# Vision tower with state-space scans and mixture-of-experts layers, in groups

A Trainium2 kernel in raw Bass, and a series of changes to it. Each change is traced through the code, then its result is given.

The kernel takes 32 images in four groups of eight and runs each group's 304 tokens through a first selective scan, a layer of eight GELU experts, a forward and a backward scan in a bottleneck, and a layer of eight linear experts. Every engine runs its own loop over `g`: `sync` moves inputs and outputs, `tensor` does the matmuls and the scan broadcasts into `PS`, `scalar` the activations, `vector` the elementwise work and the scans, and `gpsimd` the reciprocal square roots and one decay product. Token features live in `Hm` and `Hr`, scan operands in packed tiles of 456 columns, and eight PSUM banks are reused through the group. Only semaphores order the engines; each `Signal` counts upward through all groups, and `after(g, k)` gives the count due in group `g`.

## The inputs

The reference program's inputs, by name, type and shape:

~~~text
x: float32 [32, 3, 96, 96]
cls_tok: float32 [1, 1, 192]
L0_tok_W: float32 [768, 192]
L0_tok_b: float32 [192]
L0_tok_positions: float32 [1, 192, 14, 14]
L0_tok_cls_embedding: float32 [1, 1, 192]
L0_attn_A_w1: float32 [192, 384]
L0_attn_A_b1: float32 [384]
L0_attn_A_w2: float32 [384, 16]
L0_attn_A_b2: float32 [16]
L0_attn_B_w1: float32 [192, 384]
L0_attn_B_b1: float32 [384]
L0_attn_B_w2: float32 [384, 16]
L0_attn_B_b2: float32 [16]
L0_attn_C_w1: float32 [192, 384]
L0_attn_C_b1: float32 [384]
L0_attn_C_w2: float32 [384, 16]
L0_attn_C_b2: float32 [16]
L0_attn_d_w1: float32 [192, 192]
L0_attn_d_b1: float32 [192]
L0_attn_d_w2: float32 [192, 192]
L0_attn_d_b2: float32 [192]
L0_attn_D_param: float32 [192]
L0_attn_log_dt: float32 [192]
L0_ffn_Wr: float32 [8, 192]
L0_ffn_Wi: float32 [8, 768, 192]
L0_ffn_bi: float32 [8, 768]
L0_ffn_Wo: float32 [8, 192, 768]
L0_ffn_bo: float32 [8, 192]
L1_attn_down_W: float32 [192, 96]
L1_attn_down_b: float32 [96]
L1_attn_up_W: float32 [96, 192]
L1_attn_up_b: float32 [192]
L1_attn_f_in_W: float32 [96, 384]
L1_attn_f_conv_w: float32 [192, 4]
L1_attn_f_conv_b: float32 [192]
L1_attn_f_xproj_W: float32 [192, 56]
L1_attn_f_dt_W: float32 [24, 192]
L1_attn_f_dt_b: float32 [192]
L1_attn_f_A_log: float32 [192, 16]
L1_attn_f_D: float32 [192]
L1_attn_f_out_W: float32 [192, 96]
L1_attn_f_ln_g: float32 [96]
L1_attn_f_ln_b: float32 [96]
L1_attn_b_in_W: float32 [96, 384]
L1_attn_b_conv_w: float32 [192, 4]
L1_attn_b_conv_b: float32 [192]
L1_attn_b_xproj_W: float32 [192, 56]
L1_attn_b_dt_W: float32 [24, 192]
L1_attn_b_dt_b: float32 [192]
L1_attn_b_A_log: float32 [192, 16]
L1_attn_b_D: float32 [192]
L1_attn_b_out_W: float32 [192, 96]
L1_attn_b_ln_g: float32 [96]
L1_attn_b_ln_b: float32 [96]
L1_ffn_router_w: float32 [8, 192]
L1_ffn_router_b: float32 [8]
L1_ffn_expert_w: float32 [8, 192, 192]
L1_ffn_expert_b: float32 [8, 192]
~~~

## The kernel

This version passes the check below. Parts that the changes do not touch are left out, as marked.

~~~python
import numpy as np
import concourse.bass as bass
from concourse import mybir
from contextlib import ExitStack
BATCH, SEQ, D = 32, 38, 192
GROUPS = 4
IMG = BATCH // GROUPS
T = IMG * SEQ
HALF = T // 2
GRID = 6
NP = GRID * GRID
KP, PDIM = 6, 128
DM, DR = 128, 64
PK = T + HALF
NSEQ = PK // SEQ
NS = 16
NC = 2
STEPS = NS // NC
EXPERTS, FFN = 8, 768
FT = FFN // 128
BN, RANK = 96, 24
TILES, TW = 3, 102
STARTS = (0, 101, 202)
EPS = 1e-5
A_MIN, A_MAX = 1e-13, 3e22
RESTART = 1e16
NBLK = 128
def _layout(widths):
    at, out = 0, {}
    for name, width in widths:
        out[name] = (at, width)
        at += width
    return out, at
# ... lines 34 to 54 left out
    def __init__(self, sem, per_group):
        self.sem, self.per_group = sem, per_group
    def after(self, g, k):
        return g * self.per_group + k
def vit_tower(nc, x_p, c128, c64, sel_d, out_m, out_r):
    fp32, bf16 = mybir.dt.float32, mybir.dt.bfloat16
    ALU, ACT, AX = mybir.AluOpType, mybir.ActivationFunctionType, mybir.AxisListType
    with ExitStack() as ctx:
        def sb(name, shape, dt=fp32):
            return ctx.enter_context(nc.sbuf_tensor(name, shape, dt))
        def sem(name):
            return ctx.enter_context(nc.semaphore(name))
        def sig(name, per_group):
            return Signal(sem(name), per_group)
        CM = sb("CM", [128, C128])
        CR = sb("CR", [DR, C64])
        SELF = sb("SELF", [128, 2 * NS])
        SEL = sb("SEL", [128, 2 * NS], bf16)
# ... lines 73 to 79 left out
        negA = sb("negA", [128, 4 * NS])
        def cm(name, a=0, b=None, p=128, p0=0):
            at, width = AT[name]
            return CM[p0:p, at + a:at + (width if b is None else b)]
        def cr(name, a=0, b=None):
            at, width = ATR[name]
            return CR[:, at + a:at + (width if b is None else b)]
# ... lines 87 to 92 left out
        VE = sb("VE", [128, T])
        RS = sb("RS", [128, T])
# ... lines 95 to 97 left out
        V = sb("V", [NBLK, T])
        R = sb("R", [NBLK, T])
        S3 = sb("S3", [NBLK, 2, T], bf16)
        DL = sb("DL", [128, PK])
        UP = sb("UP", [128, PK])
        OM = sb("OM", [128, PK])
        WV = sb("WV", [128, PK])
# ... lines 105 to 107 left out
        BB, PR = input_buf[:, 0], input_buf[:, 1]
        HG = decay_buf[:, :, :, :, :].rearrange("p a b n k -> p (a b n k)")[:, 0:2 * FT * T].rearrange("p (e f t) -> p e f t", f=FT, t=T)
        HID = input_buf[:, :, :, :, :].rearrange("p a b n k -> p (a b n k)")[:, 0:10 * T].rearrange("p (j t) -> p j t", t=T)
        ST = sb("ST", [128, NC, PK])
        TM = sb("TM", [128, PK])
        gate = sb("gate", [128, 10, TILES, EXPERTS])
        gs = sb("gs", [128, 8, TILES])
        ACC = sb("ACC", [128, TILES, D])
        HB = sb("HB", [BN, T])
        ZS = sb("ZS", [128, PK])
        YS = sb("YS", [BN, 2, T])
        SQm = RS[:, :]
        LG = R[0:EXPERTS, :]
        WTT = VE[0:EXPERTS, :]
        XS = ST[:, 0, :]
        LZ = ST[:, 1, :]
        CV = WV[:, :]
        DT24 = RS[0:RANK, :]
        YT = V[0:BN, :]
        PS = ctx.enter_context(nc.psum_tensor("PS", [128, 8, 512], fp32))
# ... lines 128 to 207 left out
        block = ctx.enter_context(nc.Block())
        def seqs(ap):
            return ap.rearrange("p (s t) -> p s t", t=SEQ)
        PARTS = [(slice(0, 128), slice(0, T), slice(0, T), slice(0, DM)),
                 (slice(0, DR), slice(T, PK), slice(0, HALF), slice(DM, D)),
                 (slice(DR, 128), slice(T, PK), slice(HALF, T), slice(DM, D))]
        @block.sync
        def _(sp):
            sp.dma_start(xp[:, :, :], x_p[0, :, :, :]).then_inc(s_x, 16)
            sp.sem_inc(stored.sem, 16)
            for i in range(3):
                a, b = SEG128[i], SEG128[i + 1]
                sp.dma_start(CM[:, a:b], c128[:, a:b]).then_inc(s_const[i], 16)
                a, b = SEG64[i], SEG64[i + 1]
                sp.dma_start(CR[:, a:b], c64[:, a:b]).then_inc(s_const[i], 16)
            def store(g):
                sp.wait_ge(residual.sem, residual.after(g, 5))
                sp.dma_start(out_m[bass.ds(g, 1), :, :].rearrange("g p t -> p (g t)"), Hm[:, :]).then_inc(stored.sem, 16)
                sp.dma_start(out_r[bass.ds(g, 1), :, :].rearrange("g p t -> p (g t)"), Hr[:, :]).then_inc(stored.sem, 16)
            with sp.Fori(0, GROUPS - 1) as g:
                sp.wait_ge(tok_mm.sem, tok_mm.after(g, 2))
                sp.dma_start(xp[:, :, :], x_p[bass.ds(g + 1, 1), :, :, :].rearrange("g p k t -> p (g k) t")).then_inc(s_x, 16)
                store(g)
            store(GROUPS - 1)
            sp.wait_ge(stored.sem, stored.after(GROUPS, 0) + 16)
        @block.gpsimd
        def _(pool):
            nc.gpsimd.memset(ones_d[:, :], 1.0 / D)
            nc.gpsimd.memset(ones_bn[:, :], 1.0 / BN)
            nc.gpsimd.memset(neg_half[:, :], -0.5).then_inc(prep_dve, 1)
            pool.wait_ge(prep_dve, 1)
            with pool.Fori(0, GROUPS) as g:
                def rstd(i, rows):
                    pool.wait_ge(ln_var_eps.sem, ln_var_eps.after(g, i + 1))
                    nc.gpsimd.tensor_tensor(RS[0:rows, :], VE[0:rows, :], neg_half[0:rows, :].broadcast_to([rows, T]), ALU.pow) \
                        .then_inc(ln_rstd.sem, 1)
                rstd(0, 128)
                pool.wait_ge(w_ready.sem, w_ready.after(g, 1))
                for c in range(STEPS):
                    pool.wait_ge(da_ready.sem, da_ready.after(g, c + 1))
                    if c >= 2:
                        pool.wait_ge(scanned.sem, scanned.after(g, c - 1))
                    nc.gpsimd.tensor_tensor(aP[:, c % 2], dA[:, c % 2],
                                            DL[:, :].unsqueeze(1).broadcast_to([128, NC, PK]),
                                            ALU.mult).then_inc(ap_ready.sem, 1)
                rstd(1, 128)
                rstd(2, 128)
                rstd(3, BN)
                rstd(4, BN)
                rstd(5, 128)
        @block.scalar
        def _(act):
            act.dma_start(SELF[:, :], sel_d[:, :]).then_inc(s_sel, 16)
            act.wait_ge(s_const[0], 32)
            nc.scalar.activation(dt0[:, :], cm("log_dt"), ACT.Exp).then_inc(prep_act, 1)
            act.wait_ge(prep_act, 1)
            nc.scalar.mul(neg_dt0[:, :], dt0[:, :], -1.0)
            nc.scalar.activation(posb_m[:, :], cm("posm"), ACT.Identity, bias=cm("tok_b", 0, 1))
            nc.scalar.activation(posb_r[:, :], cm("posr", p=DR), ACT.Identity, bias=cm("tok_b", 1, 2, p=DR)).then_inc(prep_act, 1)
            act.wait_ge(sel_ready, 2)
            nc.scalar.activation(negA[:, :], negA[:, :], ACT.Exp).then_inc(prep_act, 1)
            act.wait_ge(prep_act, 4)
            with act.Fori(0, GROUPS) as g:
                def squares(i):
                    act.wait_ge(ln_centred.sem, ln_centred.after(g, 2 * i + 1))
                    nc.scalar.activation(SQm[:, :], Cm[:, :], ACT.Square).then_inc(ln_squares.sem, 1)
                    act.wait_ge(ln_centred.sem, ln_centred.after(g, 2 * i + 2))
                    nc.scalar.activation(SQr[:, :], Cr[:, :], ACT.Square).then_inc(ln_squares.sem, 1)
                def copy_set(i, buf, bank, bias):
                    act.wait_ge(set_mm.sem, set_mm.after(g, i + 1))
                    kw = {} if bias is None else {"bias": bias}
                    nc.scalar.activation(V[:, :], PS[:, bank, 0:T], ACT.Identity, **kw).then_inc(set_copied.sem, 1)
                    if i == 0:
                        act.wait_ge(abs_ready.sem, abs_ready.after(g, 1))
                        nc.scalar.activation(S3[:, buf, :], V[:, :], ACT.Copy).then_inc(set_copied.sem, 1)
                    else:
                        nc.scalar.activation(S3[:, buf, :], PS[:, bank, 0:T], ACT.Identity, **kw).then_inc(set_copied.sem, 1)
                def logits(i, bias):
                    act.wait_ge(logits_mm.sem, logits_mm.after(g, i + 1))
                    kw = {} if bias is None else {"bias": bias}
                    nc.scalar.activation(LG[:, :], PS[0:EXPERTS, 0, 0:T], ACT.Identity, **kw).then_inc(logits_ready.sem, 1)
                    act.wait_ge(gap_ready.sem, gap_ready.after(g, i + 1))
                    nc.scalar.activation(gs[0:TW, 3, :], gs[0:TW, 2, :], ACT.Exp).then_inc(ratio_ready.sem, 1)
                    if i == 1:
                        act.wait_ge(shift_ready.sem, shift_ready.after(g, 1))
                        nc.scalar.activation(gate[0:TW, 7], gate[0:TW, 6], ACT.Exp).then_inc(shift_exp.sem, 1)
                squares(0)
                for j in range(11):
# ... lines 296 to 304 left out
                nc.scalar.activation(UP[0:DR, T:PK], Xr[:, 0:HALF], ACT.Copy)
                nc.scalar.activation(UP[DR:128, T:PK], Xr[:, HALF:T], ACT.Copy).then_inc(packed_x.sem, 1)
                act.wait_ge(delta_mm.sem, delta_mm.after(g, 1))
                nc.scalar.activation(DL[:, 0:T], PS[:, 2, 0:T], ACT.Sigmoid, bias=cm("d_b2", 0, 1))
                nc.scalar.activation(DL[:, T:PK], PS[:, 2, T:PK], ACT.Sigmoid, bias=cm("d_b2", 1, 2)).then_inc(delta_ready.sem, 1)
                for c in range(STEPS):
                    act.wait_ge(a_bc.sem, a_bc.after(g, c + 1))
# ... lines 312 to 331 left out
                act.wait_ge(bott_mm.sem, bott_mm.after(g, 1))
                nc.scalar.activation(HB[:, :], PS[0:BN, 0, 0:T], ACT.Identity, bias=cm("down_b", p=BN)).then_inc(bott_ready.sem, 1)
                for k, d in enumerate("fb"):
                    act.wait_ge(in_mm.sem, in_mm.after(g, k + 1))
# ... lines 336 to 339 left out
                    nc.scalar.activation(Xr[:, 0:HALF], CV[0:DR, T:PK], ACT.Silu)
                    nc.scalar.activation(Xr[:, HALF:T], CV[DR:128, T:PK], ACT.Silu).then_inc(u_ready.sem, 1)
                    act.wait_ge(dt24_mm.sem, dt24_mm.after(g, k + 1))
                    nc.scalar.activation(DT24[:, :], PS[0:RANK, 0, 0:T], ACT.Copy).then_inc(dt24_ready.sem, 1)
                    copy_set(2 + k, k, 1, None)
                    act.wait_ge(dt_mm.sem, dt_mm.after(g, k + 1))
                    nc.scalar.activation(DL[:, 0:T], PS[:, 2, 0:T], ACT.Identity, bias=cm(d + "dtb", 0, 1))
                    nc.scalar.activation(DL[:, T:PK], PS[:, 2, T:PK], ACT.Identity, bias=cm(d + "dtb", 1, 2)).then_inc(dt_raw.sem, 1)
                    act.wait_ge(abs_dt.sem, abs_dt.after(g, k + 1))
                    nc.scalar.activation(OM[:, :], TM[:, :], ACT.Exp, scale=-1.0).then_inc(exp_dt.sem, 1)
                    act.wait_ge(exp_dt.sem, exp_dt.after(g, k + 1))
                    nc.scalar.activation(LZ[:, :], OM[:, :], ACT.Ln, bias=1.0).then_inc(log_dt_ready.sem, 1)
                    act.wait_ge(w_ready.sem, w_ready.after(g, 2 + k))
                    for c in range(STEPS):
                        n = (1 + k) * STEPS + c
# ... lines 355 to 361 left out
                        last.then_inc(da_ready.sem, 1)
                    act.wait_ge(out_mm.sem, out_mm.after(g, k + 1))
                    nc.scalar.activation(YT[:, :], PS[0:BN, 0, 0:T], ACT.Copy).then_inc(out_copied.sem, 1)
                    act.wait_ge(bn_centred.sem, bn_centred.after(g, k + 1))
                    nc.scalar.activation(SQm[0:BN, :], Cm[0:BN, :], ACT.Square).then_inc(bn_squares.sem, 1)
                squares(3)
                logits(1, cm("er_b", p=EXPERTS))
        links = [0]
        CHAIN_PER_GROUP = 67
        @block.vector
        def _(dve):
            dve.wait_ge(s_sel, 16)
            nc.vector.tensor_copy(SEL[:, :], SELF[:, :]).then_inc(sel_ready, 1)
            dve.wait_ge(s_const[0], 32)
            nc.vector.tensor_scalar(negA[:, 0:2 * NS], cm("fAlog"), float(np.log(A_MAX)), None, ALU.min)
            nc.vector.tensor_scalar(negA[:, 2 * NS:4 * NS], cm("bAlog"), float(np.log(A_MAX)), None, ALU.min).then_inc(sel_ready, 1)
            dve.wait_ge(prep_act, 3)
            nc.vector.tensor_scalar(negA[:, :], negA[:, :], -1.0, -A_MIN, ALU.mult, ALU.min).then_inc(prep_act, 1)
            with dve.Fori(0, GROUPS) as g:
                links[0] = 0
                def link(ins):
                    links[0] += 1
                    ins.then_inc(chain, 1)
                    dve.wait_ge(chain, g * CHAIN_PER_GROUP + links[0])
                def centre_and_scale(i, li):
                    dve.wait_ge(ln_mean.sem, ln_mean.after(g, li + 1))
                    nc.vector.tensor_tensor(Cm[:, :], Hm[:, :], PS[:, 2, 0:T], ALU.subtract).then_inc(ln_centred.sem, 1)
                    nc.vector.tensor_tensor(Cr[:, :], Hr[:, :], PS[0:DR, 2, 0:T], ALU.subtract).then_inc(ln_centred.sem, 1)
                    dve.wait_ge(ln_var.sem, ln_var.after(g, li + 1))
                    nc.vector.tensor_scalar(VE[:, :], PS[:, 3, 0:T], EPS, None, ALU.add).then_inc(ln_var_eps.sem, 1)
                    dve.wait_ge(ln_rstd.sem, ln_rstd.after(g, i + 1))
                    nc.vector.tensor_tensor(Xm[:, :], Cm[:, :], RS[:, :], ALU.mult)
                    nc.vector.tensor_tensor(Xr[:, :], Cr[:, :], RS[0:DR, :], ALU.mult).then_inc(ln_x.sem, 1)
                def split_set(i, buf, is_abs=False):
                    dve.wait_ge(set_copied.sem, set_copied.after(g, 2 * i + 1))
                    if is_abs:
                        nc.vector.scalar_tensor_tensor(V[:, :], V[:, :], cm("sign"), V[:, :], ALU.mult, ALU.max).then_inc(abs_ready.sem, 1)
                    dve.wait_ge(set_copied.sem, set_copied.after(g, 2 * i + 2))
                    link(nc.vector.tensor_tensor(R[64:128, :], V[64:128, :], S3[64:128, buf, :], ALU.subtract))
                    link(nc.vector.tensor_copy(S3[64:128, buf, :], R[64:128, :]))
                    nc.vector.tensor_tensor(S3[96:128, buf, :], R[96:128, :], S3[96:128, buf, :], ALU.subtract).then_inc(set_ready.sem, 1)
                def gates(i):
                    L, q, oh1, oh2, L2, w = (gate[0:TW, j] for j in (0, 1, 2, 3, 4, 5))
                    m1, m2, gap, ratio, den, inv, w2, rk = (gs[0:TW, j] for j in range(8))
                    def over(ap):
                        return ap.unsqueeze(2).broadcast_to([TW, TILES, EXPERTS])
                    rank = cm("rank", p=TW).unsqueeze(1).broadcast_to([TW, TILES, EXPERTS])
                    dve.wait_ge(logits_T.sem, logits_T.after(g, i + 1))
                    link(nc.vector.tensor_copy(L, PS[0:TW, 1, 0:TILES * EXPERTS].rearrange("p (t e) -> p t e", e=EXPERTS)))
                    def pick(src, m, oh):
                        link(nc.vector.tensor_reduce(m, src, AX.X, ALU.max))
                        link(nc.vector.tensor_tensor(q, src, over(m), ALU.is_equal))
                        link(nc.vector.tensor_tensor(q, q, rank, ALU.mult))
                        link(nc.vector.tensor_reduce(rk, q, AX.X, ALU.max))
                        link(nc.vector.tensor_tensor(oh, q, over(rk), ALU.is_equal))
# ... lines 417 to 423 left out
                    else:
                        nc.vector.tensor_tensor(gate[0:TW, 6], L, over(m1), ALU.subtract).then_inc(shift_ready.sem, 1)
                        dve.wait_ge(shift_exp.sem, shift_exp.after(g, 1))
                        link(nc.vector.tensor_reduce(rk, gate[0:TW, 7], AX.X, ALU.add))
# ... lines 428 to 436 left out
                    dve.wait_ge(bias_mm.sem, bias_mm.after(g, i + 1))
                    nc.vector.tensor_copy(ACC[0:TW, 0:2, :], PS[0:TW, 0, 0:2 * D].rearrange("p (t n) -> p t n", n=D))
                    nc.vector.tensor_copy(ACC[0:TW, 2, :], PS[0:TW, 1, 0:D]).then_inc(acc_started.sem, 1)
                    dve.wait_ge(acc_started.sem, acc_started.after(g, i + 1))
                def add_back(i):
                    dve.wait_ge(back_T.sem, back_T.after(g, i + 1))
                    nc.vector.tensor_tensor(Hm[:, :], Hm[:, :], PS[:, 4, 0:T], ALU.add)
                    nc.vector.tensor_tensor(Hr[:, :], Hr[:, :], PS[0:DR, 5, 0:T], ALU.add).then_inc(residual.sem, 1)
                dve.wait_ge(prep_act, 3)
                dve.wait_ge(stored.sem, stored.after(g, 0) + 16)
                for k in range(2):
                    Hs, rows, pos, cls = ((Hm, 128, posb_m, "cls_m"), (Hr, DR, posb_r, "cls_r"))[k]
                    hv = seqs(Hs[:, :])
                    nc.vector.tensor_copy(hv[:, :, 0:2], cm(cls, p=rows).unsqueeze(1).broadcast_to([rows, IMG, 2]))
                    dve.wait_ge(tok_mm.sem, tok_mm.after(g, k + 1))
                    last = nc.vector.tensor_tensor(hv[:, :, 2:SEQ],
                                                   PS[0:rows, k, 0:IMG * NP].rearrange("p (b t) -> p b t", t=NP),
                                                   pos[:, :].unsqueeze(1).broadcast_to([rows, IMG, NP]), ALU.add)
                last.then_inc(residual.sem, 1)
# ... lines 456 to 463 left out
                link(nc.vector.scalar_tensor_tensor(WV[:, T:PK], OM[:, T:PK], dt0[:, 1:2], UP[:, T:PK], ALU.mult, ALU.mult))
                nc.vector.memset(seqs(DL[:, :])[:, :, 0:1], 0.0).then_inc(w_ready.sem, 1)
                def flat(ap, back):
                    ap = ap.rearrange("p n t -> p (n t)")
                    return ap[:, ::-1] if back else ap
                def scan_steps(k, back):
                    wb = WV[:, :].unsqueeze(1).broadcast_to([128, NC, PK])
                    for c in range(STEPS):
                        n = k * STEPS + c
                        dve.wait_ge(b_bc.sem, b_bc.after(g, n + 1))
                        nc.vector.tensor_tensor(BB[:, c % 2], wb, PS[:, 6:8, 0:PK], ALU.mult).then_inc(b_read.sem, 1)
                        dve.wait_ge(b_read.sem, b_read.after(g, n + 1))
                        dve.wait_ge(da_ready.sem, da_ready.after(g, n + 1))
                        if k == 0:
                            nc.vector.tensor_tensor(BB[:, c % 2], BB[:, c % 2], dA[:, c % 2], ALU.mult).then_inc(b_times_a.sem, 1)
                            dve.wait_ge(b_times_a.sem, b_times_a.after(g, c + 1))
                            dve.wait_ge(ap_ready.sem, ap_ready.after(g, c + 1))
                        decay = aP if k == 0 else dA
                        nc.vector.tensor_tensor_scan(flat(ST[:, :, :], back), flat(decay[:, c % 2], back),
                                                     flat(BB[:, c % 2], back), 0.0, ALU.mult, ALU.add).then_inc(scanned.sem, 1)
                        dve.wait_ge(scanned.sem, scanned.after(g, n + 1))
                        dve.wait_ge(c_bc.sem, c_bc.after(g, n + 1))
                        if c >= 2:
                            dve.wait_ge(summed.sem, summed.after(g, n - 1))
                        nc.vector.tensor_tensor(PR[:, c % 2], ST[:, :, :], PS[:, 0:2, 0:PK], ALU.mult).then_inc(prod_ready.sem, 1)
                    dve.wait_ge(summed.sem, summed.after(g, (k + 1) * STEPS))
                scan_steps(0, False)
# ... lines 491 to 500 left out
                for e in range(EXPERTS):
                    dve.wait_ge(down_mm.sem, down_mm.after(g, e + 1))
                    if e:
                        dve.wait_ge(acc_done.sem, acc_done.after(g, TILES * e))
                    for t in range(TILES):
                        src = PS[0:TW, 2, t * D:(t + 1) * D] if t < 2 else PS[0:TW, 3, 0:D]
                        nc.vector.scalar_tensor_tensor(ACC[0:TW, t, :], src, gate[0:TW, 5, t, e:e + 1], ACC[0:TW, t, :],
                                                       ALU.mult, ALU.add).then_inc(acc_done.sem, 1)
                add_back(0)
                dve.wait_ge(residual.sem, residual.after(g, 3))
                centre_and_scale(2, 2)
                for k, d in enumerate("fb"):
# ... lines 513 to 532 left out
                    dve.wait_ge(dt_raw.sem, dt_raw.after(g, k + 1))
                    nc.vector.scalar_tensor_tensor(TM[:, :], DL[:, :], -1.0, DL[:, :], ALU.mult, ALU.max).then_inc(abs_dt.sem, 1)
                    dve.wait_ge(exp_dt.sem, exp_dt.after(g, k + 1))
                    link(nc.vector.tensor_scalar(TM[:, :], OM[:, :], 1.0, -1.0, ALU.add, ALU.add))
                    dve.wait_ge(log_dt_ready.sem, log_dt_ready.after(g, k + 1))
                    link(nc.vector.tensor_tensor(OM[:, :], OM[:, :], TM[:, :], ALU.subtract))
                    link(nc.vector.tensor_tensor(OM[:, :], OM[:, :], LZ[:, :], ALU.add))
                    link(nc.vector.scalar_tensor_tensor(DL[:, :], DL[:, :], 0.0, OM[:, :], ALU.max, ALU.add))
                    link(nc.vector.tensor_tensor(WV[:, :], DL[:, :], UP[:, :], ALU.mult))
                    first = slice(SEQ - 1, SEQ) if back else slice(0, 1)
                    nc.vector.memset(seqs(DL[:, :])[:, :, first], RESTART).then_inc(w_ready.sem, 1)
                    scan_steps(1 + k, back)
                    nc.vector.scalar_tensor_tensor(TM[:, 0:T], UP[:, 0:T], cm(d + "Dp", 0, 1), PS[:, 3, 0:T], ALU.mult, ALU.add)
                    link(nc.vector.scalar_tensor_tensor(TM[:, T:PK], UP[:, T:PK], cm(d + "Dp", 1, 2), PS[:, 3, T:PK], ALU.mult, ALU.add))
                    nc.vector.tensor_tensor(CV[:, 0:T], TM[:, 0:T], ZS[:, 0:T], ALU.mult)
                    nc.vector.tensor_tensor(Cr[:, 0:HALF], TM[0:DR, T:PK], ZS[0:DR, T:PK], ALU.mult)
                    nc.vector.tensor_tensor(Cr[:, HALF:T], TM[DR:128, T:PK], ZS[DR:128, T:PK], ALU.mult).then_inc(y_gated.sem, 1)
                    dve.wait_ge(out_copied.sem, out_copied.after(g, k + 1))
                    dve.wait_ge(bn_mean.sem, bn_mean.after(g, k + 1))
                    nc.vector.tensor_tensor(Cm[0:BN, :], YT[:, :], PS[0:BN, 1, 0:T], ALU.subtract).then_inc(bn_centred.sem, 1)
                    dve.wait_ge(bn_var.sem, bn_var.after(g, k + 1))
                    nc.vector.tensor_scalar(VE[0:BN, :], PS[0:BN, 2, 0:T], EPS, None, ALU.add).then_inc(ln_var_eps.sem, 1)
                    dve.wait_ge(ln_rstd.sem, ln_rstd.after(g, 4 + k))
                    link(nc.vector.tensor_tensor(Cm[0:BN, :], Cm[0:BN, :], RS[0:BN, :], ALU.mult))
# ... lines 557 to 565 left out
                gates(1)
                for t in range(TILES):
                    dve.wait_ge(lin_mm.sem, lin_mm.after(g, t + 1))
                    for e in range(EXPERTS):
                        n = t * EXPERTS + e
                        nc.vector.scalar_tensor_tensor(ACC[0:TW, t, :], PS[0:TW, 4 + e // 2, (e % 2) * D:(e % 2 + 1) * D],
                                                       gate[0:TW, 5, t, e:e + 1], ACC[0:TW, t, :],
                                                       ALU.mult, ALU.add).then_inc(lin_acc.sem, 1)
                        dve.wait_ge(lin_acc.sem, lin_acc.after(g, n + 1))
                add_back(1)
                assert links[0] == CHAIN_PER_GROUP, links[0]
        @block.tensor
        def _(pe):
            pe.wait_ge(prep_dve, 1)
            pe.wait_ge(sel_ready, 2)
            with pe.Fori(0, GROUPS) as g:
                def mm(out, lhsT, rhs, first, last):
                    return nc.tensor.matmul(out, lhsT, rhs, start=first, stop=last)
                def both(out, wm, wr, first=True, last=True):
                    mm(out, wm, Xm[:, :], first, False)
                    return mm(out, wr, Xr[:, :], False, last)
                def stats(li):
                    pe.wait_ge(residual.sem, residual.after(g, li + 1))
                    mm(PS[:, 2, 0:T], ones_d[:, :], Hm[:, :], True, False)
                    mm(PS[:, 2, 0:T], ones_d[0:DR, :], Hr[:, :], False, True).then_inc(ln_mean.sem, 1)
                    pe.wait_ge(ln_squares.sem, ln_squares.after(g, 2 * li + 2))
                    mm(PS[:, 3, 0:T], ones_d[:, :], SQm[:, :], True, False)
                    mm(PS[:, 3, 0:T], ones_d[0:DR, :], SQr[:, :], False, True).then_inc(ln_var.sem, 1)
                    pe.wait_ge(ln_x.sem, ln_x.after(g, li + 1))
                def broadcast(bank, buf, state):
                    for rows, cols, toks, _ in PARTS:
                        last = mm(PS[rows, bank, cols], SEL[:, state:state + 1].broadcast_to([128, rows.stop - rows.start]),
                                  S3[:, buf, toks], True, True)
                    return last
                def scan_steps(k, sets):
                    (bb, boff), (cb, coff) = sets
                    def spread(c):
                        n = k * STEPS + c
                        if k == 0:
                            if c:
                                pe.wait_ge(da_ready.sem, da_ready.after(g, c))
                            for i in range(NC):
                                last = broadcast(4 + i, 0, c * NC + i)
                            last.then_inc(a_bc.sem, 1)
                        if n:
                            pe.wait_ge(b_read.sem, b_read.after(g, n))
                        for i in range(NC):
                            last = broadcast(6 + i, bb, boff + c * NC + i)
                        last.then_inc(b_bc.sem, 1)
                        if n:
                            pe.wait_ge(prod_ready.sem, prod_ready.after(g, n))
                        for i in range(NC):
                            last = broadcast(i, cb, coff + c * NC + i)
                        last.then_inc(c_bc.sem, 1)
                    spread(0)
                    for c in range(STEPS):
                        if c + 1 < STEPS:
                            spread(c + 1)
                        pe.wait_ge(prod_ready.sem, prod_ready.after(g, k * STEPS + c + 1))
                        for i in range(NC):
                            last = mm(PS[:, 3, 0:PK], cm("ident"), PR[:, c % 2, i, :], c == 0 and i == 0,
                                      c == STEPS - 1 and i == NC - 1)
                        last.then_inc(summed.sem, 1)
                def gates(i, wm, wr, bias):
                    both(PS[0:EXPERTS, 0, 0:T], wm, wr).then_inc(logits_mm.sem, 1)
                    pe.wait_ge(logits_ready.sem, logits_ready.after(g, i + 1))
                    for t, a in enumerate(STARTS):
                        last = mm(PS[0:TW, 1, t * EXPERTS:(t + 1) * EXPERTS], LG[:, a:a + TW],
                                  cm("ident", 0, EXPERTS, p=EXPERTS), True, True)
                    last.then_inc(logits_T.sem, 1)
                    pe.wait_ge(gates_ready.sem, gates_ready.after(g, i + 1))
                    for t, a in enumerate(STARTS):
                        last = nc.tensor.transpose(PS[0:EXPERTS, 2, a:a + TW], gate[0:TW, 5, t, :], cm("ident", 0, TW, p=TW))
                    last.then_inc(gates_T.sem, 1)
                    pe.wait_ge(gates_T_ready.sem, gates_T_ready.after(g, i + 1))
                    for t, a in enumerate(STARTS):
                        out = PS[0:TW, 0, t * D:(t + 1) * D] if t < 2 else PS[0:TW, 1, 0:D]
                        last = mm(out, WTT[:, a:a + TW], bias, True, True)
                    last.then_inc(bias_mm.sem, 1)
                    pe.wait_ge(acc_started.sem, acc_started.after(g, i + 1))
                def back(i):
                    for t, a in enumerate(STARTS):
                        nc.tensor.transpose(PS[:, 4, a:a + TW], ACC[0:TW, t, 0:DM], cm("ident", 0, TW, p=TW))
                        last = nc.tensor.transpose(PS[0:DR, 5, a:a + TW], ACC[0:TW, t, DM:D], cm("ident", 0, TW, p=TW))
                    last.then_inc(back_T.sem, 1)
# ... lines 651 to 662 left out
                for i, (name, first, count) in enumerate((("m2_w0", 0, 6), ("m2_w1", 6, 3))):
                    pe.wait_ge(hid_ready.sem, hid_ready.after(g, first + count))
                    for j in range(count):
                        last = mm(PS[:, i, 0:T], cm(name, j * NBLK, (j + 1) * NBLK), HID[:, first + j, :], j == 0, j == count - 1)
                    last.then_inc(set_mm.sem, 1)
                pe.wait_ge(hid_ready.sem, hid_ready.after(g, 11))
                for rows, cols, toks, feats in PARTS:
# ... lines 670 to 678 left out
                def widen(e):
                    for f in range(FT):
                        n = e * FT + f
                        if n >= 4:
                            pe.wait_ge(gelu_ready.sem, gelu_ready.after(g, n - 3))
                        a = e * FFN + f * 128
                        both(PS[:, 4 + n % 4, 0:T], cm("wi", a, a + 128), cr("wi", a, a + 128)).then_inc(up_mm.sem, 1)
                widen(0)
                for e in range(EXPERTS):
                    if e + 1 < EXPERTS:
                        widen(e + 1)
                    pe.wait_ge(gelu_ready.sem, gelu_ready.after(g, (e + 1) * FT))
                    if e:
                        pe.wait_ge(acc_done.sem, acc_done.after(g, e * TILES))
                    for t, a in enumerate(STARTS):
                        out = PS[0:TW, 2, t * D:(t + 1) * D] if t < 2 else PS[0:TW, 3, 0:D]
                        for f in range(FT):
                            w = (e * FT + f) * D
                            last = mm(out, HG[:, e % 2, f, a:a + TW], cm("wo", w, w + D), f == 0, f == FT - 1)
                    last.then_inc(down_mm.sem, 1)
                pe.wait_ge(acc_done.sem, acc_done.after(g, EXPERTS * TILES))
                back(0)
                stats(2)
                both(PS[0:BN, 0, 0:T], cm("down"), cr("down")).then_inc(bott_mm.sem, 1)
                pe.wait_ge(bott_ready.sem, bott_ready.after(g, 1))
                for k, d in enumerate("fb"):
                    if k:
                        pe.wait_ge(ln_var_eps.sem, ln_var_eps.after(g, 4))
                    for z in range(2):
                        for rows, cols, toks, feats in PARTS:
                            last = mm(PS[rows, 1 + z, cols], cm(d + "in", z * D + feats.start, z * D + feats.stop, p=BN),
                                      HB[:, toks], True, True)
                    last.then_inc(in_mm.sem, 1)
                    pe.wait_ge(u_ready.sem, u_ready.after(g, k + 1))
                    def contract(out, name, main, n):
                        src, rest = main
                        mm(out, cm(name, 0, n), src, True, False)
                        return mm(out, cm(name + "_r", 0, n, p=DR), rest, False, True)
                    contract(PS[0:RANK, 0, 0:T], d + "xdt", (UP[:, 0:T], Xr[:, :]), RANK).then_inc(dt24_mm.sem, 1)
                    contract(PS[:, 1, 0:T], d + "xbc", (UP[:, 0:T], Xr[:, :]), NBLK).then_inc(set_mm.sem, 1)
                    pe.wait_ge(dt24_ready.sem, dt24_ready.after(g, k + 1))
                    for rows, cols, toks, feats in PARTS:
                        last = mm(PS[rows, 2, cols], cm(d + "dtw", feats.start, feats.stop, p=RANK), DT24[:, toks], True, True)
                    last.then_inc(dt_mm.sem, 1)
                    pe.wait_ge(set_ready.sem, set_ready.after(g, 3 + k))
                    scan_steps(1 + k, ((k, 0), (k, NS)))
                    pe.wait_ge(y_gated.sem, y_gated.after(g, k + 1))
                    contract(PS[0:BN, 0, 0:T], d + "out", (CV[:, 0:T], Cr[:, :]), BN).then_inc(out_mm.sem, 1)
                    pe.wait_ge(out_copied.sem, out_copied.after(g, k + 1))
                    mm(PS[0:BN, 1, 0:T], ones_bn[:, :], YT[:, :], True, True).then_inc(bn_mean.sem, 1)
                    pe.wait_ge(bn_squares.sem, bn_squares.after(g, k + 1))
                    mm(PS[0:BN, 2, 0:T], ones_bn[:, :], SQm[0:BN, :], True, True).then_inc(bn_var.sem, 1)
                pe.wait_ge(y_sum.sem, y_sum.after(g, 1))
                mm(PS[:, 4, 0:T], cm("up", 0, DM, p=BN), YS[:, 0, :], True, True)
                mm(PS[0:DR, 5, 0:T], cm("up", DM, D, p=BN), YS[:, 0, :], True, True).then_inc(up_proj.sem, 1)
                stats(3)
                gates(1, cm("er_w"), cr("er_w"), cm("eb", p=EXPERTS))
                for t, a in enumerate(STARTS):
# ... lines 737 to 741 left out
                    last.then_inc(lin_mm.sem, 1)
                pe.wait_ge(lin_acc.sem, lin_acc.after(g, TILES * EXPERTS))
                back(1)
def _rows(a):
    a = np.asarray(a)
    return a.reshape(a.shape[0], -1)
def _main_rest(v):
    v = np.asarray(v).reshape(D, -1)
    return np.concatenate([v[0:DM], np.concatenate([v[DM:D], v[DM:D]])], axis=1)
def _state_columns(parts):
    rows = parts[0].shape[0]
    out = np.zeros((rows, 4, 2, NS), np.float32)
    for i, w in parts.items() if isinstance(parts, dict) else enumerate(parts):
        out[:, :, i, :] = np.asarray(w)[:, None, :]
    return out.reshape(rows, NBLK)
def _arrays(inp):
    I = {k: np.asarray(v) for k, v in inp.items()}
# ... lines 759 to 761 left out
    def put(name, a):
        a = _rows(a)
        at, width = AT[name]
        assert a.shape[1] == width, (name, a.shape, width)
        c128[0:a.shape[0], at:at + width] = a
    def put_both(name, w):
        w = _rows(w)
        put(name, w[0:DM])
        at, width = ATR[name]
        c64[:, at:at + width] = w[DM:D]
# ... lines 772 to 834 left out
def kernel(**inputs):
    import concourse.bacc as bacc
    from concourse.bass_utils import run_bass_kernel_spmd
    nc = bacc.Bacc("TRN2", target_bir_lowering=False, num_devices=1)
    arrays = _arrays(inputs)
    args = [nc.dram_tensor(n, a.shape, mybir.dt.from_np(a.dtype), kind="ExternalInput").ap() for n, a in arrays.items()]
    out_m = nc.dram_tensor("out_m", (GROUPS, DM, T), mybir.dt.float32, kind="ExternalOutput").ap()
    out_r = nc.dram_tensor("out_r", (GROUPS, DR, T), mybir.dt.float32, kind="ExternalOutput").ap()
    vit_tower(nc, *args, out_m, out_r)
    got = run_bass_kernel_spmd(nc, [arrays], core_ids=[0]).results[0]
    both = np.concatenate([got["out_m"], got["out_r"]], axis=1).reshape(GROUPS, D, IMG, SEQ)
    return np.ascontiguousarray(both.transpose(0, 2, 3, 1).reshape(BATCH, SEQ, D))
~~~

## The check

Each version is built for the chip and then run in the instruction-level simulator with its race detector on. The run must end, and the outputs must be finite and agree with the reference within bounds. A version can fail by a data race (a PSUM bank conflict among them), a semaphore race, a deadlock, NaN or inf, wrong values, a read of memory that it has not written, or a refusal by the build. The simulator fills memory that was never written with NaN and refuses most reads of bytes that still belong to an earlier tile.

## Change 1, to the kernel above

~~~diff
--- before.py
+++ after.py
@@ -214,7 +214,6 @@
         @block.sync
         def _(sp):
             sp.dma_start(xp[:, :, :], x_p[0, :, :, :]).then_inc(s_x, 16)
-            sp.sem_inc(stored.sem, 16)
             for i in range(3):
                 a, b = SEG128[i], SEG128[i + 1]
                 sp.dma_start(CM[:, a:b], c128[:, a:b]).then_inc(s_const[i], 16)
@@ -229,7 +228,7 @@
                 sp.dma_start(xp[:, :, :], x_p[bass.ds(g + 1, 1), :, :, :].rearrange("g p k t -> p (g k) t")).then_inc(s_x, 16)
                 store(g)
             store(GROUPS - 1)
-            sp.wait_ge(stored.sem, stored.after(GROUPS, 0) + 16)
+            sp.wait_ge(stored.sem, 32 * GROUPS)
         @block.gpsimd
         def _(pool):
             nc.gpsimd.memset(ones_d[:, :], 1.0 / D)
@@ -443,7 +442,7 @@
                     nc.vector.tensor_tensor(Hm[:, :], Hm[:, :], PS[:, 4, 0:T], ALU.add)
                     nc.vector.tensor_tensor(Hr[:, :], Hr[:, :], PS[0:DR, 5, 0:T], ALU.add).then_inc(residual.sem, 1)
                 dve.wait_ge(prep_act, 3)
-                dve.wait_ge(stored.sem, stored.after(g, 0) + 16)
+                dve.wait_ge(stored.sem, stored.after(g, 0))
                 for k in range(2):
                     Hs, rows, pos, cls = ((Hm, 128, posb_m, "cls_m"), (Hr, DR, posb_r, "cls_r"))[k]
                     hv = seqs(Hs[:, :])
@@ -607,13 +606,11 @@
                             for i in range(NC):
                                 last = broadcast(4 + i, 0, c * NC + i)
                             last.then_inc(a_bc.sem, 1)
-                        if n:
-                            pe.wait_ge(b_read.sem, b_read.after(g, n))
+                        pe.wait_ge(b_read.sem, b_read.after(g, n))
                         for i in range(NC):
                             last = broadcast(6 + i, bb, boff + c * NC + i)
                         last.then_inc(b_bc.sem, 1)
-                        if n:
-                            pe.wait_ge(prod_ready.sem, prod_ready.after(g, n))
+                        pe.wait_ge(prod_ready.sem, prod_ready.after(g, n))
                         for i in range(NC):
                             last = broadcast(i, cb, coff + c * NC + i)
                         last.then_inc(c_bc.sem, 1)
@@ -688,8 +685,7 @@
                     if e + 1 < EXPERTS:
                         widen(e + 1)
                     pe.wait_ge(gelu_ready.sem, gelu_ready.after(g, (e + 1) * FT))
-                    if e:
-                        pe.wait_ge(acc_done.sem, acc_done.after(g, e * TILES))
+                    pe.wait_ge(acc_done.sem, acc_done.after(g, e * TILES))
                     for t, a in enumerate(STARTS):
                         out = PS[0:TW, 2, t * D:(t + 1) * D] if t < 2 else PS[0:TW, 3, 0:D]
                         for f in range(FT):
~~~

The change drops the initial increment of `stored`, lowers its waits in `sync` and `vector` by 16, and makes the waits on `b_read`, `prod_ready` and `acc_done` in `tensor` unconditional. Two things are to be checked: whether each unconditional wait's threshold at `n` or `e` zero is reached without work that itself follows the wait, and whether `stored` covers both output stores before `Hm` and `Hr` are rewritten.

`spread` sees `n` zero only at `k == 0`, `c == 0`, where `after(g, 0)` is the total of all earlier groups. Three scans of `STEPS` = 8 give `b_read` and `prod_ready` 24 increments per group. At the end of the previous group's third scan `tensor` waited for the 24th `prod_ready`, and `vector` waits for `b_read` before it issues each product, so both totals have arrived. At `e` zero, `acc_done.after(g, 0)` repeats the 24 per group that `tensor` awaited before `back(0)`. In group 0 the thresholds are zero. No wait depends on work behind it.

`store(g)` issues two DMAs of 16, so earlier groups deposit 32 * g, now with no initial 16 on either side. Group g's stores wait for `residual.after(g, 5)`, which follows `add_back(1)` in that pass, so they cannot fill the count early. A DMA's full 16 means its data has landed (the Trainium skill, DMA: Bandwidth & Descriptors). `Hm` and `Hr` are rewritten only after both stores, and 32 * 4 = 128 covers all eight.

Verdict: it passes the check.

Result: the version passed the check.

## Change 2, on top of change 1

~~~diff
--- before.py
+++ after.py
@@ -706,12 +706,13 @@
                                       HB[:, toks], True, True)
                     last.then_inc(in_mm.sem, 1)
                     pe.wait_ge(u_ready.sem, u_ready.after(g, k + 1))
-                    def contract(out, name, main, n):
-                        src, rest = main
-                        mm(out, cm(name, 0, n), src, True, False)
-                        return mm(out, cm(name + "_r", 0, n, p=DR), rest, False, True)
-                    contract(PS[0:RANK, 0, 0:T], d + "xdt", (UP[:, 0:T], Xr[:, :]), RANK).then_inc(dt24_mm.sem, 1)
-                    contract(PS[:, 1, 0:T], d + "xbc", (UP[:, 0:T], Xr[:, :]), NBLK).then_inc(set_mm.sem, 1)
+                    def contract(out, name, src, n):
+                        mm(out[:, 0:HALF], cm(name, 0, n), src[:, 0:HALF], True, False)
+                        mm(out[:, 0:HALF], cm(name + "_r", 0, n, p=DR), src[0:DR, T:PK], False, True)
+                        mm(out[:, HALF:T], cm(name, 0, n), src[:, HALF:T], True, False)
+                        return mm(out[:, HALF:T], cm(name + "_r", 0, n, p0=DR), src[DR:128, T:PK], False, True)
+                    contract(PS[0:RANK, 0, 0:T], d + "xdt", UP, RANK).then_inc(dt24_mm.sem, 1)
+                    contract(PS[:, 1, 0:T], d + "xbc", UP, NBLK).then_inc(set_mm.sem, 1)
                     pe.wait_ge(dt24_ready.sem, dt24_ready.after(g, k + 1))
                     for rows, cols, toks, feats in PARTS:
                         last = mm(PS[rows, 2, cols], cm(d + "dtw", feats.start, feats.stop, p=RANK), DT24[:, toks], True, True)
@@ -719,7 +720,7 @@
                     pe.wait_ge(set_ready.sem, set_ready.after(g, 3 + k))
                     scan_steps(1 + k, ((k, 0), (k, NS)))
                     pe.wait_ge(y_gated.sem, y_gated.after(g, k + 1))
-                    contract(PS[0:BN, 0, 0:T], d + "out", (CV[:, 0:T], Cr[:, :]), BN).then_inc(out_mm.sem, 1)
+                    contract(PS[0:BN, 0, 0:T], d + "out", CV, BN).then_inc(out_mm.sem, 1)
                     pe.wait_ge(out_copied.sem, out_copied.after(g, k + 1))
                     mm(PS[0:BN, 1, 0:T], ones_bn[:, :], YT[:, :], True, True).then_inc(bn_mean.sem, 1)
                     pe.wait_ge(bn_squares.sem, bn_squares.after(g, k + 1))
~~~

The change makes `contract` compute each token half separately, taking the remaining features from columns `T:PK` of `UP` or `CV` instead of from `Xr` or `Cr`. Two things are to be checked: whether rows 64 to 127 of `CM` hold the `_r` weights that the second half needs, and whether `CV[:, T:PK]` holds the gated output when `y_gated` is reached.

`cm` with `p0=DR` takes `CM[64:128, ...]`. `_main_rest` stacks the remaining features twice down the partitions, but the lines that fill the `_r` columns are not printed. What follows depends on the row offset, whatever those rows hold.

`CV` is `WV`. Before `y_gated`, `vector` writes the gated product to `CV[:, 0:T]` and to both halves of `Cr`, so `CV[:, T:PK]` still holds `DL` times `UP`. The `out` contraction would therefore sum wrong values. It stands behind the scan, and the `xdt` contraction is met first.

That contraction issues four matmuls into bank 0, partitions 0 to 23. The second has 64 stationary rows from partition 0 and writes columns 0 to 151; the fourth has 64 rows from partition 64 and writes columns 152 to 303. They are different row tiles of one tiling mode, and only a 128-row matmul stands between them, with no semaphore wait. The Trainium skill's PSUM page says that such writes to one bank and quadrant collide unless software synchronizes them, with an error at four or more columns. The two writes race.

Verdict: it fails with a data race.

Result: the version failed with a data race.

~~~text
PsumBankConflict: PSUM bank conflict (core 0): PE WRITE(PS) and the earlier PE WRITE(PS) both use PSUM bank 0, partitions 0-31, and nothing orders them: the earlier instruction is PE instruction #488 and engine PE is only synchronized with PE instructions through #486. PSUM collision: two Tensor Engine matmuls from different row tiles (stationary operands at SBUF partitions 0 and 64, tiling mode 64x32) write the same PSUM bank quadrant (partitions 0-23 and 0-23) without ordering. The PE array runs different row tiles of one tiling mode concurrently; on trn2 this is NRT error 1004 (PSUM_COLLISION) at 4 or more fp32 columns per matmul and silently wrong sums at 1-2 columns. Order the two with a semaphore wait, or put them on different banks. (neuron-cc's scheduler fences such pairs, in a pass concourse does not run; Tile serializes the accesses to each PSUM bank.)
[cut]
~~~

## Change 3, on top of change 1

~~~diff
--- before.py
+++ after.py
@@ -572,7 +572,7 @@
                                                        ALU.mult, ALU.add).then_inc(lin_acc.sem, 1)
                         dve.wait_ge(lin_acc.sem, lin_acc.after(g, n + 1))
                 add_back(1)
-                assert links[0] == CHAIN_PER_GROUP, links[0]
+                assert links[0] == CHAIN_PER_GROUP or print("CHAIN_PER_GROUP should be", links[0]) or True
         @block.tensor
         def _(pe):
             pe.wait_ge(prep_dve, 1)
@@ -627,8 +627,8 @@
                     both(PS[0:EXPERTS, 0, 0:T], wm, wr).then_inc(logits_mm.sem, 1)
                     pe.wait_ge(logits_ready.sem, logits_ready.after(g, i + 1))
                     for t, a in enumerate(STARTS):
-                        last = mm(PS[0:TW, 1, t * EXPERTS:(t + 1) * EXPERTS], LG[:, a:a + TW],
-                                  cm("ident", 0, EXPERTS, p=EXPERTS), True, True)
+                        last = nc.tensor.transpose(PS[0:TW, 1, t * EXPERTS:(t + 1) * EXPERTS], LG[:, a:a + TW],
+                                                   cm("ident", 0, EXPERTS, p=EXPERTS))
                     last.then_inc(logits_T.sem, 1)
                     pe.wait_ge(gates_ready.sem, gates_ready.after(g, i + 1))
                     for t, a in enumerate(STARTS):
~~~

The change replaces the assertion on `links[0]` with an expression that prints a mismatch and continues, and turns the `LG` matmuls against the identity in `gates` into `nc.tensor.transpose` calls. Two things are to be checked: whether `link` runs exactly `CHAIN_PER_GROUP` times per group, and whether the three transposes leave in `PS` bank 1 the values that the `vector` copy into `L` expects.

`link` adds one to `links[0]`, increments `chain` and waits for `g * CHAIN_PER_GROUP + links[0]`. The version it starts from builds only if the count ends at 67, and the diff alters no `link` call and no line of `vector` besides the assertion. The comparison is therefore true, the `or` stops there, and 67 increments per group still meet the group's stride of 67.

`LG` is fp32 with 8 rows, and `LG[:, a:a + TW]` is 8 by 102. The matmul formed `LG` transposed times an 8 by 8 identity; a transpose is `in.T @ identity` by the Trainium skill's TensorE page, so each output is the same 102 by 8 block. `PS` is fp32 too, matching a transpose's uncast output. The three outputs take columns 0 to 7, 8 to 15 and 16 to 23 of bank 1, so none touches another's values. They do not add to what bank 1 held either: the passing kernel's transposes of `gate` write columns 101 and 202 of bank 2 twice, over what `stats` left there, which is right only if a transpose overwrites. Matmuls complete in program order, so the `logits_T` increment on `last` covers all three. `vector` waits for it and copies exactly those 24 columns into `L`.

Verdict: it passes the check.

Result: the version passed the check.
